# A change to a kernel

A Trainium2 kernel in raw Bass. Each change is traced through the code before it is run; then its result is given, and at the end why.

## The inputs

From the reference program:

~~~python
kernel_name = 'mk_gnn_preln_d1_gnn_r8_ac0864'
_drawn_inputs = setup_inputs
def setup_inputs(seed: int=0):
    np.random.seed(seed)
    _w = jnp.asarray
    def _rec_inputs():
        import jax
        import jax.numpy as jnp
        _gk = jax.random.key(seed)
        x = -0.0005121 + 1.001 * jax.random.normal(jax.random.fold_in(_gk, 1), (12500, 64), jnp.float32)
        src = jax.random.randint(jax.random.fold_in(_gk, 2), (200000,), 0, 12500, jnp.int32)
        dst = jnp.minimum((12500 * jax.random.uniform(jax.random.fold_in(_gk, 3), (200000,)) ** 2.0).astype(jnp.int32), 99999)
        _o = jnp.argsort(dst, stable=True)
        src = src[_o]
        dst = dst[_o]
        return (x, src, dst)
    x, src, dst = _rec_inputs()
    def _L0_gnn_setup():
        import jax, jax.numpy as jnp
        import numpy as np
        N_NODES = 6250
        N_EDGES = 100000
        D_FEAT = 64
        D_HID = 128
        key = jax.random.key(seed)
        k_hid, k_w1, k_w2, k_src, k_dst = jax.random.split(key, 5)
        hid = jax.random.normal(k_hid, (N_NODES, D_FEAT), dtype=jnp.float32)
        W1 = jax.random.normal(k_w1, (2 * D_FEAT, D_HID), dtype=jnp.float32) * (1.0 / np.sqrt(2 * D_FEAT))
        b1 = jnp.zeros((D_HID,), dtype=jnp.float32)
        W2 = jax.random.normal(k_w2, (D_HID, D_FEAT), dtype=jnp.float32) * (1.0 / np.sqrt(D_HID))
        b2 = jnp.zeros((D_FEAT,), dtype=jnp.float32)
        src_idx = jax.random.randint(k_src, (N_EDGES,), 0, N_NODES, dtype=jnp.int64 if jax.config.jax_enable_x64 else jnp.int32)
        dst_idx = jax.random.randint(k_dst, (N_EDGES,), 0, N_NODES, dtype=jnp.int64 if jax.config.jax_enable_x64 else jnp.int32)
        return {'hid': hid, 'W1': W1, 'b1': b1, 'W2': W2, 'b2': b2, 'src_idx': src_idx, 'dst_idx': dst_idx}
    _L0_gnn_all = _L0_gnn_setup()
    _L0_gnn_in = {k: v for k, v in _L0_gnn_all.items() if k in ('W1', 'b1', 'W2', 'b2')}
    del _L0_gnn_all
    return {'x': x, 'src': src, 'dst': dst, 'L0_gnn_W1': _L0_gnn_in['W1'], 'L0_gnn_b1': _L0_gnn_in['b1'], 'L0_gnn_W2': _L0_gnn_in['W2'], 'L0_gnn_b2': _L0_gnn_in['b2']}
def setup_inputs(seed=0):
    import zlib
    import numpy as np
    out = dict(_drawn_inputs(seed))
    spreads = {'L0_gnn_b1': (0.0, 0.1), 'L0_gnn_b2': (0.0, 0.1)}
    factors = {}
    for name, (base, spread) in spreads.items():
        noise = np.random.default_rng([zlib.crc32(name.encode()), seed]).standard_normal(out[name].shape)
        drawn = base * np.exp(spread * noise) if base else spread * noise
        out[name] = jnp.asarray(drawn.astype(out[name].dtype))
    for name, factor in factors.items():
        out[name] = (out[name] * factor).astype(out[name].dtype)
    return out
~~~

## The kernel

This version passes the check below. Parts that the changes do not touch are left out, as marked.

~~~python
import math
from contextlib import ExitStack
import concourse.bass as bass
from concourse import mybir
F32 = mybir.dt.float32
BF16 = mybir.dt.bfloat16
I32 = mybir.dt.int32
ALU = mybir.AluOpType
U16 = mybir.dt.uint16
ACT = mybir.ActivationFunctionType
AX = mybir.AxisListType
NODES, FEAT, HID, EDGES = 12500, 64, 128, 200000
EPS = 1e-5
NP = 125
NT = NODES // NP
# ... lines 16 to 20 left out
STAGES, HS = 4, 2
WIN = 128
QE = 512
QUADS = -(-EDGES // QE)
FULL = EDGES // QE
REST = EDGES - FULL * QE
CHUNKS = -(-EDGES // 128)
QT = -(-QUADS // 128)
RAW, RAW_A = 10, 6
SLOTS, RING = 36, 26
AHEAD_LEAST, AHEAD_STEP = 8, 48
WINDOWS = 8
COUNTS = 16
Q0 = 28
COUPLES = -(-(QUADS - Q0) // 2)
GROUP_SIZES = ((128, 4), (320, 2), (QT * 128, 1))
def groups():
    first, sizes = Q0, []
    for to, size in GROUP_SIZES:
        while first < min(to, QUADS):
            sizes.append(range(first, min(first + size, QUADS)))
            first += size
    return sizes
GROUPS = groups()
GROUP = [None] * Q0 + [i for i, quads in enumerate(GROUPS) for _ in quads]
def couple(m):
    return range(Q0 + 2 * m, min(Q0 + 2 * m + 2, QUADS))
def couple_of(n):
    return (n - Q0) // 2
BLOCKS = []
# ... lines 51 to 55 left out
BLOCK = [k for m in range(COUPLES) for k, groups_k in enumerate(BLOCKS) if GROUP[Q0 + 2 * m] in groups_k]
BLOCK_END = [couple_of(GROUPS[groups_k[-1]][-1]) for groups_k in BLOCKS]
# ... lines 58 to 60 left out
def groups_to(k):
    return sum(len(p) for p in BLOCKS[:k])
# ... lines 63 to 65 left out
ACOLS = 12800
BT = 4
BATCHES = NT // BT
LATE = 4
RISE = NODES / (EDGES / QE) ** 2
# ... lines 71 to 77 left out
MEAN_BLOCK = [min(BLOCK[couple_of(last_quad(b))] + 1, len(BLOCKS) - 1) for b in range(BATCHES)]
BEFORE, AFTER = 0.75, 1.75
def near(n):
    first = math.ceil(RISE * max(n - BEFORE, 0) ** 2 - 1 - 0.01)
# ... lines 82 to 91 left out
ROUND_TALLIES, TALLY_ROUND, TALLY_PLACES = 6, 3, 12
VECTOR_TALLIES = (1, 4)
def tallies(m):
    first = ROUND_TALLIES * (m - TALLY_ROUND)
# ... lines 96 to 120 left out
MEAN_AT_OF = [BLOCK_END[k] + 2 for k in MEAN_BLOCK]
# ... lines 122 to 125 left out
ORDER = sorted(range(BATCHES), key=lambda b: MEAN_AT_OF[b])
MEAN_AT = [MEAN_AT_OF[b] for b in ORDER]
# ... lines 128 to 130 left out
def gnn_kernel(nc, x, src, dst, W1, b1, W2, b2, out):
# ... lines 132 to 136 left out
    with ctx:
# ... lines 138 to 143 left out
        ident = sb("ident", [128, 128])
# ... lines 145 to 150 left out
        w2 = sb("w2", [HID, FEAT])
        fold = sb("fold", [FEAT + 1, FEAT + 1])
        xs = sb("xs", [NP, NT, FEAT])
# ... lines 154 to 160 left out
        most, inverse = sb("most", [NP, 2, BT]), sb("inverse", [NP, 2, BT])
        acc = sb("acc", [128, ACOLS])
        sums = acc[0:FEAT + 1, :]
        count = sb("count", [128, COUNTS])
        sums_u = sb("sums_u", [HID, 2, 2 * WIN])
        raw_stats = sums_u[:, :, :].rearrange("p k w -> p (k w)")[:, 0:24 * RAW].rearrange("p (j s) -> p j s", s=6)
        NE = QT * QE
        ZERO_DVE, ZERO_ACT = (2 * NE, 2 * NE + 3800), (2 * NE + 3800, 2 * NE + 6600)
# ... lines 169 to 184 left out
        idx_raw = sb("idx_raw", [128, 4 * RAW], I32)
        src_e = sb("src_e", [128, QT * 512], I32)
        rel_e = sb("rel_e", [128, QT * 512])
        rel_q = sb("rel_q", [128, QT, QE], BF16)
        rows_of = [rel_q[:, :, :].rearrange("p t e -> p (t e)"), rows_b[:, :]]
        g = sb("g", [128, SLOTS, 4 * HID])
        slots = g[:, :, :].rearrange("p k c -> p (k c)")
        P_AT, UNIT_COLS = RAW * 512, 2 * UNIT * HID
        HT_AT = SLOTS * 512 - PAIRS * NP
        RAW_AT = HT_AT - 4 * RAW * FEAT
        HT_SLOT, RAW_SLOT = HT_AT // 512, RAW_AT // 512
        p_stage = [slots[0:NP, P_AT + k * UNIT_COLS:P_AT + (k + 1) * UNIT_COLS] for k in range(STAGES)]
        ht = slots[:, HT_AT:HT_AT + PAIRS * NP].rearrange("p (b n) -> p b n", n=NP)
        raw_h = slots[:, RAW_AT:RAW_AT + 4 * RAW * FEAT].rearrange("p (j f) -> p j f", f=FEAT)
        def above_ring(at, words, dt):
            at += RING * 512
            return slots[:, at:at + words].bitcast(dt)
        low_digits = slots[:, RING * 512:RING * 512 + 512]
        low_hot = [above_ring(512 + 256 * k, 256, BF16) for k in range(TALLY_PLACES)]
# ... lines 204 to 215 left out
        assert 5 * NC <= SPANS * DENSE and (SPANS + 2) * DENSE <= 1060 and DENSE <= NC and DGROUPS <= 20 and TALLY_PLACES <= 14
        work = sb("work", [128, STAGES * UNIT_COLS + 512])
        q_stage = [work[0:NP, k * UNIT_COLS:(k + 1) * UNIT_COLS] for k in range(STAGES)]
        raw_t = rows_b[:, :].bitcast(F32).rearrange("p (n k e) -> p n k e", n=2, k=4)
        spans_i = work[0:1, STAGES * UNIT_COLS:STAGES * UNIT_COLS + 512].bitcast(I32)
        w1_flat = w1[:, :, :, :].rearrange("p a b h -> p (a b h)")
        qw = [(work if k < 4 else w1_flat)[:, HID * (k % 4):HID * (k % 4 + 1)] for k in range(WINDOWS)]
        member = work[:, 512:2560].rearrange("p (k c w) -> p k c w", k=2, c=8)
        spreads = [work[:, 2560 + 1024 * k:2560 + 1024 * (k + 1)] for k in range(2)]
        windows_of = member[0:1, 1, 0:4, :].rearrange("o c w -> o (c w)").bitcast(I32)
        z_all = [ctx.enter_context(nc.psum_tensor(f"z{i}", [128, 1024], F32)) for i in range(2)]
        single = [ctx.enter_context(nc.psum_tensor(f"bank{i}", [128, 512], F32))[:, :] for i in (2, 3, 6, 7)]
        halves = [z[:, 512 * k:512 * (k + 1)] for z in z_all for k in range(2)]
# ... lines 229 to 235 stand in the diff
        h_bank, rows_bank = bank[0:2], (bank[2:4], bank[4:6])
        idents, consts, pads, w1_zero, eps_there, zeroed, fold_done = sems(
            "idents consts pads w1_zero eps_there zeroed fold_done")
# ... lines 239 to 245 left out
        p_out, q_out = ([sem(f"{table}_out{k}") for k in range(STAGES)] for table in "pq")
        raw_in = sems("raw_in_a raw_in_b")
        raw_scaled, raw_h_done, raw_psum, raw_turned, raw_p_psum, raw_p_done = sems(
            "raw_scaled raw_h_done raw_psum raw_turned raw_p_psum raw_p_done")
# ... lines 250 to 260 left out
        spread_done, zq_done, z_done, r_done, u_psum, u_copied, v_psum, v_done = sems(
# ... lines 262 to 266 left out
        p_rows_in, turned_done, product_done, edges_psum, added_done, v_dense_psum, dense_added, dense_range = sems(
            "p_rows_in turned_done product_done edges_psum added_done v_dense_psum dense_added dense_range")
        tally_in = [sem(f"tally_in{k}") for k in range(BUFFERS)]
        o_psum, most_done, inverse_done, mean_done, out_done = sems("o_psum most_done inverse_done mean_done out_done")
# ... lines 271 to 278 left out
        q_v = q_table[0:NODES, :].rearrange("(b p j) h -> p b (j h)", p=NP, j=2)
# ... lines 280 to 293 left out
        def banks_of(u):
            return -(-unit_pairs(u) // 2)
        def banks_to(u):
            return sum(banks_of(k) for k in range(u))
        def all_out(k):
# ... lines 299 to 304 stand in the diff
            return sum(chunks_of(n) for n in couple(m))
        def rows_of_p(m):
            k = slot(Q0 + 2 * m)
            return g[:, k:k + 2, :].rearrange("p k c -> p (k c)")[:, 0:HID * chunks_in(m)]
        def rows_landed(m):
            rounds, k = divmod(m, RING // 2)
            return 128 * (rounds - (2 * k < RAW)) + 16 * chunks_in(m)
        def first_nodes(eng, n):
            _, nodes = nc.values_load_multi_w_load_instructions(
                base_i[0:1, n:min(n + 8, QUADS)], engines=[eng.engine], min_val=0, max_val=NODES - 1,
                skip_runtime_bounds_check_because="dst holds nodes")
            return nodes
        def if_one_window(eng, fast, general):
            eng.wait_ge(widest_done, 1)
            most_nodes = eng.value_load(widest[0:1, 0:1], min_val=0, max_val=NODES + WIN)
            with eng.If(most_nodes < WIN):
# ... lines 321 to 326 left out
        def first_rows_in(eng):
            eng.wait_ge(raw_p_done, RAW)
            for k in range(RAW // 2, RING // 2):
                eng.wait_ge(gathered[k], 128)
        def items(eng, per_quad, per_window, after=None):
# ... lines 332 to 345 left out
        def _(sp):
            def load_edges(what, to, loaded):
                at = (QT - 1) * 128 * QE
                rows = FULL - (QT - 1) * 128
                sp.dma_start(to[:, 0:QT - 1, :],
                             what[0:at].rearrange("(t p e) -> p t e", p=128, e=QE)).then_inc(loaded, 16)
                sp.dma_start(to[0:rows, QT - 1, :],
                             what[at:at + rows * QE].rearrange("(p e) -> p e", e=QE)).then_inc(loaded, 16)
                sp.dma_start(to[rows:rows + 1, QT - 1, 0:REST],
                             what[FULL * QE:EDGES].rearrange("(p e) -> p e", p=1)).then_inc(loaded, 16)
            sp.dma_start(idx_raw[:, :].rearrange("p (n c) -> p n c", c=4),
                         src[Q0 * QE:(Q0 + RAW) * QE].rearrange("(n p c) -> p n c", p=128, c=4)).then_inc(idx_in, 16)
            for n, (u, to) in enumerate(zip(LOADS, LOADS[1:])):
# ... lines 359 to 361 left out
                sp.dma_start(tiles[SPLIT:NP], x_v[SPLIT:NP, b, :]).then_inc(x_in[n], 16)
            sp.wait_ge(pads, 1)
            load_edges(src, src_i, src_in)
            def store_units(table, stage, staged, stored):
                for u in range(UNITS):
                    b = slice(UNIT * u, UNIT * u + unit_pairs(u))
                    rows = stage[u % STAGES].rearrange("p (b h) -> p b h", h=2 * HID)[:, 0:unit_pairs(u), :]
                    sp.wait_ge(staged, banks_to(u + 1))
                    sp.dma_start(table[0:SPLIT, b, :], rows[0:SPLIT]).then_inc(stored[u % STAGES], 16)
                    sp.dma_start(table[SPLIT:NP, b, :], rows[SPLIT:NP]).then_inc(stored[u % STAGES], 16)
# ... lines 372 to 375 left out
            sp.dma_start(q_table[NODES:NODES + WIN, :], zeros[0:WIN, :]).then_inc(q_pad, 16)
# ... lines 377 to 383 left out
            def store_means(k):
# ... lines 385 to 388 left out
                sp.dma_start(out_v[SPLIT:NP, s, :], tiles[SPLIT:NP]).then_inc(out_done, 16)
            def load_window(i, first):
# ... lines 391 to 393 left out
                sp.dma_start(qw[k], q_table[bass.ds(first, WIN), :]).then_inc(window_in[k], 16)
# ... lines 395 to 437 left out
            def fast():
                stores = 0
                sp.wait_ge(rel_out, 16)
                for m in range(COUPLES):
                    if m % 2 == 0:
                        load_rows(m // 2)
                    for n in couple(m):
                        if (n - Q0) % 8 == 0:
                            firsts = first_nodes(sp, n)
# ... lines 447 to 455 left out
            def general():
                def load_general(n, j, m):
# ... lines 458 to 460 left out
                    sp.dma_start(qw[0], q_table[bass.ds(at, WIN), :]).then_inc(w_loaded, 16)
# ... lines 462 to 467 left out
        def _(pool):
            nc.gpsimd.memset(ident[:, :], 0.0).then_inc(idents, 1)
            pool.wait_ge(idents, 1)
            nc.gpsimd.affine_select(out=ident[:, :], in_=ident[:, :], compare_op=ALU.not_equal, fill=1.0,
                                    base=0, pattern=[[-1, 128]], channel_multiplier=1).then_inc(idents, 1)
            nc.gpsimd.iota(columns[:, :], pattern=[[1, WIN]], base=0, channel_multiplier=0,
# ... lines 474 to 476 left out
            nc.gpsimd.iota(shift[:, :], pattern=[[WIN, MOST]], base=0, channel_multiplier=0,
                           allow_small_or_imprecise_dtypes=True).then_inc(consts, 1)
            pool.wait_ge(idx_in, 16)
            for n in range(RAW):
                for j in range(4 * n, 4 * n + 4):
                    nc.gpsimd.indirect_dma_start(
                        out=raw_h[:, j, :], out_offset=None, in_=x,
                        in_offset=bass.IndirectOffsetOnAxis(ap=idx_raw[:, j:j + 1], axis=0)).then_inc(raw_in[n >= RAW_A], 16)
            for k in range(STAGES):
                pool.wait_ge(p_out[k], all_out(k))
            def gather(n):
                r = n - Q0
                if r == RAW or n % 128 == 0:
                    pool.wait_ge(src_table, n // 128 + 1)
                if r == RAW_SLOT:
                    pool.wait_ge(raw_psum, RAW // 2)
                if r == HT_SLOT:
                    pool.wait_ge(q_psum, UNITS)
                if r >= RING and (r - RING) % 4 == 0:
                    ahead = max(AHEAD_LEAST, RING - 4 * ((r - RING) // AHEAD_STEP))
                    pool.wait_ge(u_psum, (r - ahead) // 2 + 2)
                for j in range(chunks_of(n)):
                    nc.gpsimd.indirect_dma_start(
                        out=g[:, slot(n), j * HID:(j + 1) * HID], out_offset=None, in_=p_table,
                        in_offset=bass.IndirectOffsetOnAxis(ap=src_e[:, 4 * n + j:4 * n + j + 1], axis=0))\
                        .then_inc(gathered[slot(n) // 2], 16)
            def fast():
                for n in range(Q0 + RING, QUADS):
                    gather(n)
            def general():
                first_rows_in(pool)
                pool.wait_ge(src_table, QT)
                for n in range(QUADS):
                    pool.wait_ge(rows_used, n + 1)
                    for j in range(4):
                        nc.gpsimd.indirect_dma_start(
                            out=g[:, 0, j * HID:(j + 1) * HID], out_offset=None, in_=p_table,
# ... lines 514 to 519 left out
        def _(act):
# ... lines 521 to 525 left out
            act.dma_start(b1_all[:, :], b1.rearrange("(o h) -> o h", o=1).to_broadcast([NP, HID])).then_inc(b1_in, 16)
            act.dma_start(w2[:, :], W2).then_inc(w2_in, 16)
            act.wait_ge(fold_done, 1)
            act.dma_start(fold[FEAT:FEAT + 1, 0:FEAT], b2.rearrange("(o f) -> o f", o=1)).then_inc(b2_in, 16)
# ... lines 530 to 535 left out
            def root_of(n, rows, to):
                act.wait_ge(m2_done, n + 1)
                nc.scalar.activation(to, to, ACT.Sqrt, bias=eps[0:rows, :], scale=1.0 / FEAT).then_inc(std_done, 1)
# ... lines 539 to 541 left out
            def ht_of(u):
                b = slice(UNIT * u, UNIT * u + unit_pairs(u))
                act.wait_ge(ht_psum, u + 1)
                nc.scalar.activation(ht[:, b, :], h_bank[u % 2][:, 0:NP * unit_pairs(u)]
                                     .rearrange("p (b n) -> p b n", n=NP), ACT.Relu).then_inc(ht_done, 1)
            def p_of(u):
                act.wait_ge(p_psum, u + 1)
                if u >= STAGES:
                    act.wait_ge(p_out[u % STAGES], 32 * (u // STAGES))
                for m in range(banks_of(u)):
                    nc.scalar.copy(p_stage[u % STAGES][:, 512 * m:512 * (m + 1)],
                                   rows_bank[u % 2][m][0:NP, :]).then_inc(p_staged, 1)
# ... lines 554 to 566 left out
            def raw_t_of(r):
                act.wait_ge(raw_psum, r + 1)
# ... lines 569 to 572 left out
            def raw_p_of(n):
                act.wait_ge(raw_p_psum, n + 1)
                nc.scalar.copy(g[:, n, :], bank[6 + n % 2][:, :]).then_inc(raw_p_done, 1)
# ... lines 576 to 588 left out
            def spread_of(m):
# ... lines 590 to 592 left out
                at, w = 2 * QE * (m % 2), 128 * chunks_in(m)
# ... lines 594 to 597 left out
                for k, i in enumerate(PARTS[m]):
                    w = 128 * sum(chunks_of(n) for n in couple(m) if GROUP[n] == i)
                    j = (parts_to(m) + k) % COUNTS
                    to = spreads[m % 2][:, at:at + w]
                    nc.scalar.activation(to, to, ACT.Relu, bias=1.0, scale=-1.0, accum_out=count[:, j:j + 1])\
                        .then_inc(spread_done, 1)
# ... lines 604 to 615 stand in the diff
                nc.scalar.activation(rows_of_p(m), z[:, 0:HID * chunks_in(m)], ACT.Relu).then_inc(r_done, 1)
            def copy_sums(k):
                w = WIN * len(BLOCKS[k])
                act.wait_ge(u_psum, BLOCK_END[k] + 1)
                nc.scalar.copy(sums_u[:, k % 2, 0:w], u_bank[k % 2][:, 0:w]).then_inc(u_copied, 1)
# ... lines 621 to 662 left out
            def general():
                first_rows_in(act)
                def window_general(n, j, m):
# ... lines 666 to 670 left out
                    nc.scalar.copy(sums_u[:, 0, 0:WIN], u_bank[0][:, 0:WIN]).then_inc(u_moved, 1)
# ... lines 672 to 674 left out
        def _(dve):
# ... lines 676 to 681 left out
            nc.vector.tensor_copy(fold[:, :], ident[0:FEAT + 1, 0:FEAT + 1]).then_inc(fold_done, 1)
            nc.vector.memset(sums[:, ZERO_DVE[0]:ZERO_DVE[1]], 0.0).then_inc(v_zero, 1)
            def squares_of(n, st, a_two, a_diff, a_var):
                dve.wait_ge(stats_done, n + 1)
                nc.vector.tensor_tensor(a_two, st[:, :, 1], st[:, :, 4], ALU.add).then_inc(two_done, 1)
                nc.vector.tensor_tensor(a_diff, st[:, :, 1], st[:, :, 4], ALU.subtract).then_inc(diff_done, 1)
                nc.vector.tensor_tensor(a_var, st[:, :, 2], st[:, :, 5], ALU.add).then_inc(var_done, 1)
# ... lines 689 to 692 left out
                nc.vector.tensor_tensor(a_var, a_var, a_diff, ALU.add).then_inc(m2_done, 1)
# ... lines 694 to 711 left out
            def normalise(u):
# ... lines 713 to 716 left out
                for i in range(2 * unit_pairs(u)):
                    t = 2 * UNIT * u + i
                    last = nc.vector.tensor_scalar(hs[:, u % HS, i, :], xs[:, t, :], rstd[:, t:t + 1],
                                                   shift_n[:, t:t + 1], ALU.mult, ALU.add)
# ... lines 721 to 729 left out
                if u == 6:
                    dve.wait_ge(src_in, 48)
                    nc.vector.tensor_copy(src_f[:, 0, :], src_i[:, 0, :]).then_inc(src_cast, 1)
            def raw_scales(n, at, to):
                dve.wait_ge(raw_in[at > 0], 64 * (to - at))
                for j in range(4 * at, 4 * to):
                    last = nc.vector.bn_stats(raw_stats[:, j, :], raw_h[:, j, :])
                last.then_inc(stats_done, 1)
                s = slice(4 * at, 4 * to)
                squares_of(n, raw_stats[:, s, :], r_two[:, s], r_diff[:, s], r_var[:, s])
                scales_of(n, r_two[:, s], r_var[:, s], r_rstd[:, s], r_shift[:, s])
                rows = raw_h[:, s, :]
                nc.vector.tensor_tensor(rows, rows, r_rstd[:, s].unsqueeze(2).to_broadcast([128, 4 * (to - at), FEAT]),
                                        ALU.mult).then_inc(raw_scaled, 1)
                dve.wait_ge(raw_scaled, 1 + (at > 0))
                dve.wait_ge(shift_done, n + 1)
                nc.vector.tensor_tensor(rows, rows, r_shift[:, s].unsqueeze(2).to_broadcast([128, 4 * (to - at), FEAT]),
                                        ALU.add).then_inc(raw_h_done, 1)
            def q_of(u):
                dve.wait_ge(q_psum, u + 1)
                if u >= STAGES:
                    dve.wait_ge(q_out[u % STAGES], 32 * (u // STAGES))
                for m in range(banks_of(u)):
                    nc.vector.tensor_tensor(q_stage[u % STAGES][:, 512 * m:512 * (m + 1)]
                                            .rearrange("p (t h) -> p t h", h=HID),
                                            rows_bank[(UNITS + u) % 2][m][0:NP, :].rearrange("p (t h) -> p t h", h=HID),
                                            b1_all[:, :].unsqueeze(1).to_broadcast([NP, 4, HID]),
                                            ALU.add).then_inc(q_staged, 1)
            raw_scales(len(LOADS) - 1, 0, RAW_A)
# ... lines 759 to 774 left out
            for t in range(QT):
                nc.vector.tensor_scalar(limit[:, t:t + 1], rows_f[:, :], float(128 * t - LATE), 0.0,
                                        ALU.add, ALU.max).then_inc(limit_done, 1)
# ... lines 778 to 785 left out
            first = Q0
            nc.vector.memset(base[:, 0:Q0], 0.0).then_inc(base_done, 1)
            for k, (to, size) in enumerate(GROUP_SIZES):
# ... lines 789 to 794 left out
                first = to
# ... lines 796 to 803 left out
            nc.vector.scalar_tensor_tensor(worst[:, :], early[:, :], float(WIN), span[:, :],
                                           ALU.mult, ALU.add).then_inc(worst_done, 1)
            edge, below, above = limit[0:Q0, 0:1], early[0:Q0, 0:1], early[0:Q0, 1:2]
            dve.wait_ge(worst_done, 1)
            nc.vector.tensor_scalar(edge, rows_f[0:Q0, :], -BEFORE, 0.0, ALU.add, ALU.max).then_inc(dense_range, 1)
# ... lines 809 to 811 left out
            nc.vector.scalar_tensor_tensor(below, low[0:Q0, 0:1], 1.0, edge, ALU.add, ALU.is_lt).then_inc(dense_range, 1)
            dve.wait_ge(dense_range, 3)
            nc.vector.tensor_scalar(edge, rows_f[0:Q0, :], AFTER, 0.0, ALU.add, ALU.max).then_inc(dense_range, 1)
# ... lines 815 to 817 left out
            nc.vector.tensor_tensor(above, edge, high[0:Q0, 0:1], ALU.is_lt).then_inc(dense_range, 1)
            dve.wait_ge(dense_range, 6)
            nc.vector.tensor_tensor(below, below, above, ALU.add).then_inc(dense_range, 1)
            dve.wait_ge(dense_range, 7)
            nc.vector.scalar_tensor_tensor(worst[0:Q0, 0:1], below, float(WIN), worst[0:Q0, 0:1],
                                           ALU.mult, ALU.add).then_inc(worst_done, 1)
# ... lines 824 to 827 left out
            nc.vector.tensor_copy(worst_i[:, :], bank[2][0:1, :]).then_inc(worst_done_i, 1)
            dve.wait_ge(worst_done_i, 1)
            nc.vector.tensor_reduce(widest[:, :], worst_i[:, 0:QUADS], AX.X, ALU.max).then_inc(widest_done, 1)
            nc.vector.tensor_copy(spans_i[:, :], bank[1][0:1, :]).then_inc(span_done_i, 1)
# ... lines 832 to 841 left out
            def spread_of(m):
# ... lines 843 to 846 left out
                for k, i in enumerate(PARTS[m]):
                    w = 128 * sum(chunks_of(n) for n in couple(m) if GROUP[n] == i)
                    row = 2 * QE * (m % 2) + at
                    j = (parts_to(m) + k) % COUNTS
                    nc.vector.tensor_scalar(spreads[m % 2][:, at:at + w], rows_of[m // 2 % 2][:, row:row + w], rows_f[:, :],
                                            0.0, ALU.is_equal, ALU.add, accum_out=count[:, j:j + 1]).then_inc(spread_done, 1)
                    at += w
            def members_of(m):
                if m >= 2:
                    dve.wait_ge(u_psum, m - 1)
                nc.vector.tensor_tensor(member[:, m % 2, :, :],
                                        columns_p.unsqueeze(1).to_broadcast([128, 8, WIN]),
                                        rel_e[:, NC + 8 * m:NC + 8 * m + 8].unsqueeze(2).to_broadcast([128, 8, WIN]),
                                        ALU.is_equal).then_inc(m_made, 1)
            def add_sums(k, firsts):
                dve.wait_ge(v_psum, k + 1)
                for j, i in enumerate(BLOCKS[k]):
# ... lines 864 to 882 stand in the diff
                nc.vector.tensor_scalar(digit_i.bitcast(I32), src_e[:, 0:NC], 9, None, ALU.arith_shift_right)\
                    .then_inc(edge_keys, 1)
                dve.wait_ge(edge_keys, 1)
# ... lines 886 to 888 left out
                nc.vector.scalar_tensor_tensor(high_key, rel_e[:, 0:NC], float(HIGH_DIGITS), digit, ALU.mult, ALU.add)\
                    .then_inc(edge_keys, 1)
                nc.vector.scalar_tensor_tensor(low_key, digit, -512.0, src_of_edge, ALU.mult, ALU.add)\
                    .then_inc(edge_keys, 1)
                for k in range(4):
                    nc.vector.tensor_scalar(low_digits[:, 128 * k:128 * (k + 1)], columns[:, :], float(128 * k), None, ALU.add)\
                        .then_inc(edge_keys, 1)
                nc.vector.tensor_reduce(of_node, ident[0:125, 0:125].rearrange("p (j a) -> p j a", a=HIGH_DIGITS), AX.X, ALU.add)\
# ... lines 897 to 915 left out
            def dense(m):
# ... lines 917 to 924 left out
                if m == PRODUCT_LAST + 1:
                    dve.wait_ge(product_done, SPANS * DENSE)
                    nc.vector.tensor_reduce(added, parts_d, AX.X, ALU.add).then_inc(added_done, 1)
# ... lines 928 to 931 left out
                if m == PRODUCT_LAST + 2:
                    dve.wait_ge(v_dense_psum, 1)
                    dve.wait_ge(v_done, groups_to(BLOCK[m - 2]))
                    nc.vector.tensor_tensor(sums[:, 0:DENSE], sums[:, 0:DENSE], tally_bank[1][0:FEAT + 1, 0:DENSE], ALU.add)\
                        .then_inc(dense_added, 1)
            def fast():
                spread_of(0)
                dve.wait_ge(dst_table, QT)
                dve.wait_ge(columns_done, 1)
# ... lines 941 to 946 stand in the diff
                        if m < MEMBER_FROM:
                            if m - 1 in MEAN_AT:
                                dve.wait_ge(o_psum, MEAN_AT.index(m - 1) + 1)
                            members_of(m)
                        for p in tallies(m):
# ... lines 952 to 959 stand in the diff
                    for i in range(BATCHES):
                        if MEAN_AT[i] + 1 == m:
                            means(i)
            def general():
# ... lines 964 to 966 left out
                nc.vector.tensor_scalar(windows_of[:, :], spans_i[:, :], WIN.bit_length() - 1, None,
                                        ALU.arith_shift_right).then_inc(windows_shifted, 1)
                dve.wait_ge(windows_shifted, 1)
                nc.vector.tensor_scalar(windows_of[:, :], windows_of[:, :], 1, None, ALU.add)\
# ... lines 971 to 974 left out
                def window_general(n, j, m):
# ... lines 976 to 985 left out
                    nc.vector.tensor_reduce(count[:, 0:1], spreads[0][:, 0:QE], AX.X, ALU.add).then_inc(counted, 1)
                    dve.wait_ge(q_spread, m)
                    dve.wait_ge(rows_in, gathers)
                    nc.vector.tensor_tensor(g[:, 1, :], bank[0][:, :], g[:, 0, :], ALU.add).then_inc(z_made, 1)
                    dve.wait_ge(v_made, m)
                    nc.vector.tensor_tensor(v, v, v_bank[:, 0:WIN], ALU.add).then_inc(item_done, 1)
# ... lines 992 to 999 left out
        def _(pe):
# ... lines 1001 to 1020 left out
            for u in range(UNITS + 1):
# ... lines 1022 to 1030 left out
                if u == 9:
                    pe.wait_ge(src_cast, 1)
                    turn_edges(src_f, 0, bank[6], src_psum)
# ... lines 1034 to 1038 left out
            def turn_raw(r):
                pe.wait_ge(raw_h_done, 1 + (2 * r >= RAW_A))
                if r < 2:
                    pe.wait_ge(ht_done, UNITS)
                else:
                    pe.wait_ge(raw_turned, r - 1)
                for k in range(4):
                    j = 8 * r + 2 * k
                    last = nc.tensor.transpose(h_bank[r % 2][:, 128 * k:128 * (k + 1)],
                                               raw_h[:, j:j + 2, :].rearrange("p j f -> p (j f)"), ident[:, :])
                last.then_inc(raw_psum, 1)
            def products_raw(n):
                pe.wait_ge(raw_turned, n // 2 + 1)
                if n < 2:
                    pe.wait_ge(src_table, 1)
                else:
                    pe.wait_ge(raw_p_done, n - 1)
                for k in range(2):
                    last = nc.tensor.matmul(bank[6 + n % 2][:, 256 * k:256 * (k + 1)], raw_t[:, n // 2 % 2, 2 * (n % 2) + k, :],
# ... lines 1058 to 1061 left out
            for r in range(RAW // 2):
# ... lines 1063 to 1068 left out
            pe.wait_ge(raw_p_done, RAW)
# ... lines 1070 to 1074 left out
            pe.wait_ge(raw_turned, RAW // 2)
# ... lines 1076 to 1113 left out
            def add_rows(m):
                if 2 * m < RAW:
                    pe.wait_ge(raw_p_done, 2 * m + 2)
                else:
                    pe.wait_ge(gathered[slot(Q0 + 2 * m) // 2], rows_landed(m))
                for n in couple(m):
                    w = HID * chunks_of(n)
                    last = nc.tensor.matmul(z[:, 512 * (n % 2):512 * (n % 2) + w], ident[:, :], g[:, slot(n), 0:w],
                                            start=False, stop=True)
                last.then_inc(z_done, 1)
            def sum_edges(m):
                pe.wait_ge(r_done, m + 1)
                if m < MEMBER_FROM:
                    pe.wait_ge(m_made, m + 1)
                k = BLOCK[m]
                for n in couple(m):
                    i = GROUP[n]
                    at = WIN * BLOCKS[k].index(i)
                    for c in range(chunks_of(n)):
                        last = nc.tensor.matmul(u_bank[k % 2][:, at:at + WIN], g[:, slot(n), HID * c:HID * (c + 1)],
# ... lines 1134 to 1161 stand in the diff
                i, j = TALLIES[p]
                pe.wait_ge(high_hot_done, p + 1)
                if not on_vector(p):
# ... lines 1165 to 1176 left out
            def turn_p(k):
# ... lines 1178 to 1182 left out
                for j in range(-(-span_of(k) // 128)):
                    rows = min(128, span_of(k) - 128 * j)
                    last = nc.tensor.transpose(turned[:, 128 * j:128 * j + rows], p_rows[0:rows, j, :], ident[0:rows, 0:rows])
                last.then_inc(turned_done, 1)
            def dense(m):
                if m == TALLY_ROUND - 1:
                    pe.wait_ge(q_dense_in, 16)
                    nc.tensor.transpose(tally_bank[1][:, 0:DENSE], q_dense, ident[0:DENSE, 0:DENSE]).then_inc(q_dense_psum, 1)
# ... lines 1191 to 1203 left out
                if m == PRODUCT_LAST + 1:
                    pe.wait_ge(added_done, 3)
                    for i in range(DGROUPS):
                        at, to = PER_GROUP * i, min(PER_GROUP * (i + 1), DENSE)
                        nc.tensor.matmul(tally_bank[1][FEAT:FEAT + 1, at:to], edges_d[:, i:i + 1], of_node[:, 0:to - at],
                                         start=True, stop=True)
                    nc.tensor.matmul(tally_bank[1][0:FEAT, 0:DENSE], w2[:, :], by_count, start=True, stop=True)\
# ... lines 1211 to 1232 stand in the diff
                    pe.wait_ge(m_made, m)
                    for c in range(4):
                        last = nc.tensor.transpose(turn_bank[:, 128 * c:128 * (c + 1)], member[:, 0, c, :], ident[:, :])
# ... lines 1236 to 1238 left out
                    for c in range(4):
                        last = nc.tensor.matmul(bank[0][:, HID * c:HID * (c + 1)], spreads[0][:, 128 * c:128 * (c + 1)],
                                                qw[0], start=True, stop=True)
                    last.then_inc(q_spread, 1)
                    pe.wait_ge(r_made, m)
                    for c in range(4):
                        last = nc.tensor.matmul(u_bank[0][:, 0:WIN], g[:, 2, HID * c:HID * (c + 1)], member[:, 0, c, :],
# ... lines 1246 to 1252 stand in the diff
                items(pe, None, window_general)
                pe.wait_ge(all_added, 1)
                for i in range(BATCHES):
                    turn_sums(i)
# ... lines 1257 to 1273 left out
~~~

## The check

Each version is built for the chip and then run in the instruction-level simulator with its race detector on. The run must end, and the outputs must be finite and agree with the reference within bounds. A version can fail by a data race, a semaphore race, a deadlock, NaN or inf, wrong values, a read of memory that it has not written, or a refusal by the build. The simulator fills memory that was never written with NaN and refuses most reads of bytes that still belong to an earlier tile. The race detector takes semaphore waits and drains, with what follows from them, as order. Queue order serves between TensorE's matmuls and transposes, except in the row-tile case below; on another engine it does not order a compute instruction's write after an earlier compute instruction's read, whatever the distance. It also counts as data races, when nothing orders them, two engines on one PSUM bank and 32-partition quadrant, reads included; two matmuls from different row tiles of one tiling mode into one bank and quadrant; and two Pool instructions in which different Q7 cores both read or both write the same 16 partitions, the cores being counted from each operand's start partition. A wait on an engine's compute instruction covers its earlier compute instructions. Most reads of SBUF or PSUM bytes last written under another tensor's name are refused, padding included.

## Change 1, to the kernel above

~~~diff
--- before.py
+++ after.py
@@ -229,7 +229,9 @@
         bank = halves[0:2] + single[0:2] + halves[2:4] + single[2:4]
         u_bank, turn_bank = bank[2:4], bank[4]
         o = bank[7][0:NP, WIN:WIN + BT * (FEAT + 1)].rearrange("p (t f) -> p t f", t=BT)
+        o_last = bank[5][0:NP, WIN:WIN + BT * (FEAT + 1)].rearrange("p (t f) -> p t f", t=BT)
         v_bank = bank[6][0:FEAT + 1, 0:2 * WIN]
+        v_last = bank[4][0:FEAT + 1, 0:2 * WIN]
         columns_p = bank[7][:, 0:WIN]
         z, turned = z_all
         tally_bank = [turned[:, 512 * k:512 * (k + 1)] for k in range(2)]
@@ -299,6 +301,10 @@
             return 32 * len(range(k, UNITS, STAGES))
         def slot(n):
             return (n - Q0) % RING
+        def o_of(i):
+            return o_last if i == BATCHES - 1 else o
+        def v_of(k):
+            return v_last if k == len(BLOCKS) - 1 else v_bank
         def fars_to(m):
             return max(m - SPREAD_FROM, 0) + max(m - MEMBER_FROM, 0)
         def chunks_in(m):
@@ -604,12 +610,12 @@
                     at += w
             def members_of(m):
                 act.wait_ge(u_psum, m - 1)
-                for c in range(8):
+                for c in range(chunks_in(m)):
                     last = nc.scalar.activation(member[:, m % 2, c, :], columns[:, :], ACT.Abs,
                                                 bias=rel_e[:, NC + 8 * m + c:NC + 8 * m + c + 1], scale=-1.0)
                 last.then_inc(far_done, 1)
                 act.wait_ge(far_done, fars_to(m + 1))
-                to = member[:, m % 2, :, :]
+                to = member[:, m % 2, 0:chunks_in(m), :]
                 nc.scalar.activation(to, to, ACT.Relu, bias=1.0, scale=-1.0)
             def relu(m):
                 act.wait_ge(z_done, m + 1)
@@ -864,19 +870,19 @@
                     if j:
                         dve.wait_ge(v_done, groups_to(k) + j)
                     v = sums[:, bass.ds(firsts[(GROUPS[i][0] - Q0) % 8], WIN)]
-                    nc.vector.tensor_tensor(v, v, v_bank[:, WIN * j:WIN * (j + 1)], ALU.add).then_inc(v_done, 1)
+                    nc.vector.tensor_tensor(v, v, v_of(k)[:, WIN * j:WIN * (j + 1)], ALU.add).then_inc(v_done, 1)
             def means(i):
                 b, k = ORDER[i], i % 2
                 dve.wait_ge(o_psum, i + 1)
                 if i >= 2:
                     dve.wait_ge(mean_done, i - 1)
-                nc.vector.tensor_scalar(most[:, k, :], o[:, :, FEAT], 1.0, None, ALU.max).then_inc(most_done, 1)
+                nc.vector.tensor_scalar(most[:, k, :], o_of(i)[:, :, FEAT], 1.0, None, ALU.max).then_inc(most_done, 1)
                 dve.wait_ge(most_done, i + 1)
                 nc.vector.reciprocal(inverse[:, k, :], most[:, k, :]).then_inc(inverse_done, 1)
                 dve.wait_ge(inverse_done, i + 1)
                 for j in range(BT):
                     t = BT * b + j
-                    last = nc.vector.scalar_tensor_tensor(xs[:, t, :], o[:, j, 0:FEAT], inverse[:, k, j:j + 1],
+                    last = nc.vector.scalar_tensor_tensor(xs[:, t, :], o_of(i)[:, j, 0:FEAT], inverse[:, k, j:j + 1],
                                                           xs[:, t, :], ALU.mult, ALU.add)
                 last.then_inc(mean_done, 1)
             def edge_keys_of():
@@ -941,6 +947,8 @@
                 dve.wait_ge(windows, 1)
                 dve.wait_ge(v_zero, 4)
                 for m in range(COUPLES + 4):
+                    if 2 <= m < COUPLES + 2 and (m - 2) % 4 == 0:
+                        firsts = first_nodes(dve, Q0 + 2 * (m - 2))
                     if m + 1 < min(SPREAD_FROM, COUPLES):
                         spread_of(m + 1)
                     if m < COUPLES:
@@ -952,8 +960,6 @@
                             high_hot_of(p)
                         dense(m)
                     if 2 <= m < COUPLES + 2:
-                        if (m - 2) % 4 == 0:
-                            firsts = first_nodes(dve, Q0 + 2 * (m - 2))
                         k = BLOCK[m - 2]
                         if m - 2 == BLOCK_END[k]:
                             add_sums(k, firsts)
@@ -1134,28 +1140,28 @@
                                                 member[:, m % 2, 4 * (n % 2) + c, :], start=n == GROUPS[i][0] and c == 0,
                                                 stop=n == GROUPS[i][-1] and c == chunks_of(n) - 1)
                 last.then_inc(u_psum, 1)
-            def turn_counts(parts, at):
+            def turn_counts(v, parts, at):
                 for j in parts:
-                    nc.tensor.matmul(v_bank[FEAT:FEAT + 1, at:at + WIN], count[:, j % COUNTS:j % COUNTS + 1], ident[:, :],
+                    nc.tensor.matmul(v[FEAT:FEAT + 1, at:at + WIN], count[:, j % COUNTS:j % COUNTS + 1], ident[:, :],
                                      start=j == parts[0], stop=j == parts[-1])
             def times_w2(k):
-                if k:
+                if k and k < len(BLOCKS) - 1:
                     pe.wait_ge(v_done, groups_to(k))
                 for j, i in enumerate(BLOCKS[k]):
                     parts = [parts_to(m) + p for m in range(COUPLES) for p, of in enumerate(PARTS[m]) if of == i]
-                    turn_counts(parts, WIN * j)
+                    turn_counts(v_of(k), parts, WIN * j)
                 w = WIN * len(BLOCKS[k])
                 pe.wait_ge(u_copied, k + 1)
-                nc.tensor.matmul(v_bank[0:FEAT, 0:w], w2[:, :], sums_u[:, k % 2, 0:w],
+                nc.tensor.matmul(v_of(k)[0:FEAT, 0:w], w2[:, :], sums_u[:, k % 2, 0:w],
                                  start=True, stop=True).then_inc(v_psum, 1)
             def turn_sums(i):
                 b = ORDER[i]
-                if i:
+                if 0 < i < BATCHES - 1:
                     pe.wait_ge(mean_done, i)
                 for j in range(BT):
                     t = BT * b + j
                     first = 2 * NP * (t // 2) + t % 2
-                    last = nc.tensor.matmul(o[:, j, :], sums[:, first:first + 2 * NP - 1:2], fold[:, :],
+                    last = nc.tensor.matmul(o_of(i)[:, j, :], sums[:, first:first + 2 * NP - 1:2], fold[:, :],
                                             start=True, stop=True)
                 last.then_inc(o_psum, 1)
             def tally(p):
@@ -1211,22 +1217,28 @@
                         .then_inc(v_dense_psum, 1)
             def fast():
                 spread_q(0)
-                for m in range(COUPLES + 3):
-                    if m < COUPLES:
-                        add_rows(m)
-                    if 2 <= m < COUPLES + 2 and m - 2 == BLOCK_END[BLOCK[m - 2]]:
+                def turn_batch(i):
+                    pe.wait_ge(v_done, groups_to(MEAN_BLOCK[ORDER[i]] + 1))
+                    if ORDER[i] == 0:
+                        pe.wait_ge(dense_added, 1)
+                    turn_sums(i)
+                for m in range(COUPLES):
+                    add_rows(m)
+                    if m >= 2 and m - 2 == BLOCK_END[BLOCK[m - 2]]:
                         times_w2(BLOCK[m - 2])
                     dense(m)
                     if m + 1 < COUPLES:
                         spread_q(m + 1)
-                    if m < COUPLES:
-                        sum_edges(m)
+                    sum_edges(m)
                     for i in range(BATCHES):
                         if MEAN_AT[i] == m:
-                            pe.wait_ge(v_done, groups_to(MEAN_BLOCK[ORDER[i]] + 1))
-                            if ORDER[i] == 0:
-                                pe.wait_ge(dense_added, 1)
-                            turn_sums(i)
+                            turn_batch(i)
+                assert BLOCK_END[-2:] == [COUPLES - 2, COUPLES - 1]
+                for k in (len(BLOCKS) - 2, len(BLOCKS) - 1):
+                    times_w2(k)
+                for i in range(BATCHES):
+                    if MEAN_AT[i] >= COUPLES:
+                        turn_batch(i)
             def general():
                 def window_general(n, j, m):
                     loads = pe.to_reg(m * 16)
@@ -1246,7 +1258,7 @@
                                                 start=c == 0, stop=c == 3)
                     last.then_inc(u_made, 1)
                     pe.wait_ge(counted, m)
-                    turn_counts(range(1), 0)
+                    turn_counts(v_bank, range(1), 0)
                     pe.wait_ge(u_moved, m)
                     nc.tensor.matmul(v_bank[0:FEAT, 0:WIN], w2[:, :], sums_u[:, 0, 0:WIN],
                                      start=True, stop=True).then_inc(v_made, 1)
~~~

### Trace

1. The diff, hunk by hunk.
   - Hunk 1 adds `o_last` (bank[5], columns 128 to 387) and `v_last` (bank[4], columns 0 to 255).
   - Hunk 2 adds `o_of(i)`, which picks `o_last` for the last batch, and `v_of(k)`, which picks `v_last` for the last block.
   - Hunk 3 makes ACT's `members_of` write `chunks_in(m)` chunks instead of 8.
   - Hunk 4 makes `add_sums` and `means` on the Vector engine read through `v_of` and `o_of`.
   - Hunk 5 moves `firsts = first_nodes(dve, ...)` to the top of the trip.
   - Hunk 6 gives `turn_counts` a PSUM argument, exempts the last block in `times_w2` from the `v_done` wait, and exempts the last batch in `turn_sums` from the `mean_done` wait.
   - Hunk 7 shortens PE's loop to COUPLES trips and puts the last two `times_w2` and the late batches after it.
   - Hunk 8 passes `v_bank` in the general path.

2. Sizes. QUADS = 391 and FULL = 390, so quad 390 holds 320 edges, which is 3 chunks. COUPLES = ceil(363/2) = 182, and couple(181) is quad 390 alone. From quad 320 on, each group is one quad. A couple must lie in one block for `BLOCKS[k].index(i)`, and a block holds at most two groups because `sums_u` has 2*WIN columns. So block L-2 (L blocks) is quads 388 and 389 with end couple 180, and block L-1 is quad 390 with end 181. The assert `[COUPLES - 2, COUPLES - 1]` = [180, 181] holds.

3. Hunk 3: does PE read a chunk that is no longer written? For m = 181, c runs 0 to 2. `sum_edges(181)` has n = 390, n%2 = 0, and reads 4*0+c for c < 3. For a full couple, 8 chunks are written and 8 read. The Relu covers the same slice, after `far_done`. The increment stays one per call, so `fars_to` still counts correctly.

4. Hunk 1: the banks. bank[4] and bank[5] are `halves[2:4]`, the two halves of `turned`, hence `tally_bank[0]` and `tally_bank[1]`. Could a Vector read of them still be open when PE writes? Vector's `dense(m)` lies inside `if m < COUPLES`, so its PRODUCT_LAST + 2 step comes before trip 182, and PE's matching steps fall in its shortened loop. PE waited `added_done` 3 in that loop, and Vector's add follows `product_done` reaching `SPANS * DENSE`, so the product reads of `turned` are over. The dense add reads `tally_bank[1]`, which is bank[5]. The batch with `ORDER[i] == 0` waits `dense_added` before any `turn_sums` issued after it, and the last batch is issued no earlier. Some readers of `turned` are in lines left out; the printed waits close the visible ones.

5. Hunk 7: `sums_u` and `u_bank` reuse. `copy_sums(L-1)` waits u_psum 182, from `sum_edges(181)`. `times_w2(L-3)`, end 179, is issued at m = 181 ahead of that. The Trainium skill says MATMULs complete in program order, so `sums_u[:, k % 2]` is free. `times_w2(L-3)` also waits `u_copied`, which frees `u_bank`. PE's waits for the last two blocks' `u_copied` depend on u_psum 181 and 182, already issued, so no cycle shows.

6. Hunk 6, the removed `v_done` wait. Previously `if k: pe.wait_ge(v_done, groups_to(k))` preceded every write of `v_bank`. It protected the bank. Did it carry anything else? In `add_sums(k, firsts)` the Vector engine does `dve.wait_ge(v_psum, k + 1)`, and only `if j:` waits `v_done` for `groups_to(k) + j`. For j = 0 no own wait exists. The order of block k's first add after block k-1's last add went through PE: v_done, then PE's matmul, then v_psum.

7. Run the tail. Vector trip m = 182: `add_sums(L-2)` waits v_psum L-1, adds group 388, waits `v_done` for it, then adds group 389. Trip m = 183: `add_sums(L-1)` waits v_psum L and adds group 390 with j = 0. PE's v_psum L now comes from `times_w2(L-1)`, which waits only `u_copied` L. ACT's copy waits only u_psum 182. `times_w2(L-2)` before it waited `groups_to(L-2)`, which stops at block L-3. None of these covers group 389's add.

8. Do the two adds touch the same bytes? Each writes `sums[:, first:first+128]` in place. With RISE = 12500/390.625² ≈ 0.0819, quad 389 starts near node 12396 and quad 390 near 12460. The windows overlap by about 64 columns, so the second add reads and rewrites what the first wrote. The Trainium skill says that the Vector engine's drain does not make a same-engine read after write safe without a semaphore.

9. Could another wait stand between them on the Vector queue? The moved `first_nodes` needs (183-2)%4 == 0, and 181%4 = 1, so it does not run. At the end of trip 182, `means(i)` runs if MEAN_AT[i] = 181. Its `most_done` wait on a later Vector instruction would cover the add. Batch 0 aside, that needs a batch whose MEAN_BLOCK ends at couple 179, so a last quad of 384 or 385. `last_quad` is left out. Batch 23 ends at node 12000, at quad 382.7. With LATE = 4 that gives 386, couple 179, MEAN_AT 182. Batch 22 gives about 378, MEAN_AT 178; batch 24 is capped at 183. On that estimate no means runs in trip 182. MEAN_AT 182 runs in trip 183 after the add.

10. The rest. `o_last` for the last batch needs no `mean_done`, since means(23) reads bank[7] and `o_last` is bank[5]. Late `turn_batch` calls wait `v_done` through their block. Vector's earlier `first_nodes` still follows `windows`, with the same index. In the general path every add goes through `v_bank`, and bank[5] is written once at the end.

11. Weighing. The banks, shapes and loop counts close. The removed wait also ordered the Vector engine's last accumulation after the one before it, and nothing printed replaces it, on overlapping columns of `sums`. It would be closed only if a batch falls exactly at MEAN_AT 181, which the estimate does not give. The race detector is expected to report the two adds as a data race before values are compared.

Verdict before the run: it fails with a data race (chance of passing: 13 in 100).

### Result

The version failed with a data race.

~~~text
RaceCondition: Single-core race (core 0)
READ(acc) without proper synchronization with prior op WRITE(acc) which is DVE instruction #2013, but this READ is only synchronized with DVE instructions through #2012.
Prior Instruction I-23473 : DVE TensorTensor out=[dt.float32@acc_set:R[DVE_tmp_23476][[12800, 65], [1, 128]]] in=[dt.float32@acc_set:R[DVE_tmp_23476][[12800, 65], [1, 128]], dt.float32@bank6_set+128:[[512, 65], [1, 128]]] op=AluOpType.add  update:S[v_done]++1
Current Instruction I-23479 : DVE TensorTensor out=[dt.float32@acc_set:R[DVE_tmp_23482][[12800, 65], [1, 128]]] in=[dt.float32@acc_set:R[DVE_tmp_23482][[12800, 65], [1, 128]], dt.float32@z1_set:[[1024, 65], [1, 128]]] op=AluOpType.add  update:S[v_done]++1
~~~

## Trying a fix

Steps 6 to 9 found it: the prior TensorTensor reading `bank6_set+128` is quad 389's add, the current one reading `z1_set` is quad 390's with `j` = 0. It needs a `v_done` wait in `add_sums`; one on PE would again tie `v_last` to the earlier adds.

~~~diff
--- before.py
+++ after.py
@@ -868,5 +868,5 @@
                 dve.wait_ge(v_psum, k + 1)
                 for j, i in enumerate(BLOCKS[k]):
-                    if j:
+                    if k or j:
                         dve.wait_ge(v_done, groups_to(k) + j)
                     v = sums[:, bass.ds(firsts[(GROUPS[i][0] - Q0) % 8], WIN)]
~~~

Quad 390's add now waits for all `groups_to(k)` earlier adds, so its read of `acc` follows quad 389's write. Those increments come from earlier instructions of the same queue, so no cycle arises, and the last `v_done` increment is ordered after the counted ones. The risk left is a second race that the first hid, such as a late batch reading `sums` beside the last add; the estimated columns are disjoint. Chance of passing: 86 in 100.

The patched version passed the check.

The run confirms that quad 389's add lacked an order before quad 390's, and it showed no second fault; the patched version was not run on a chip. The patch cures the fault. For a middle block's j = 0 add the wait orders nothing new, as PE waited `v_done` there. Restoring the last block's wait in `times_w2` would also mend it, but takes back the last block's exemption from that wait.

## Why change 1 failed

The Trainium skill's Vector engine page gives the deciding rule: the drain does not make a same-engine read after write safe, and trn2 read stale tail columns. Before the change the `v_done` wait in `times_w2` guarded the reuse of `v_bank` and, through `v_psum`, also ordered each block's first add after the block before. A chip can therefore lose part of a sum when the adds run back to back (not run).

The trace in hindsight. The forecast was right, and for the real cause. Steps 6 and 7 decided it. Step 8's arithmetic recounts, and so do step 9's counts: on its estimate of `last_quad` batches 22 and 23 give MEAN_AT 178 and 182.

Two labels slip. Step 1 counts eight hunks where the diff has nine, because its hunk 5 is two of them. The "groups" 388, 389 and 390 of step 7 are quads, whose group numbers in `GROUPS` are 189, 190 and 191.

Step 9 estimated `last_quad`, whose lines are left out; the race report settles that no covering wait stood between the adds. Step 2 inferred the contents of the last two blocks from left-out lines; the report's operands bear it out. Step 4 left unprinted readers of `turned` open. The run of the patched version went to its end with `o_last` and `v_last` in use and reported no race there.

To carry over. When a second PSUM buffer lets a cross-engine wait be dropped, list every order that wait carried; here it also ordered two in-place Vector adds on overlapping columns of `sums`, which the Vector queue alone does not order.
